# A change to a kernel

A Trainium2 kernel in Tile for eight cores. Each change is traced through the code before it is run; then its result is given, and at the end why.

## The inputs

From the reference program:

~~~python
kernel_name = 'mk_conv_seq_d2_conv_nhwc64_677f05'
~~~

The reference program's inputs, by name, type and shape, before any split over the cores:

~~~text
x: bfloat16 [4, 256, 256, 64]
L0_conv_g1: bfloat16 [64]
L0_conv_b1: bfloat16 [64]
L0_conv_g2: bfloat16 [64]
L0_conv_b2: bfloat16 [64]
L0_conv_w_te: bfloat16 [64, 128]
L0_conv_b_te: bfloat16 [128]
L0_conv_w_fc: bfloat16 [256, 256]
L0_conv_b_fc: bfloat16 [256]
L0_conv_w_tp: bfloat16 [128, 64]
L0_conv_b_tp: bfloat16 [64]
L0_conv_w_fe: bfloat16 [64, 128]
L0_conv_b_fe: bfloat16 [128]
L0_conv_w_dw: bfloat16 [3, 3, 1, 128]
L0_conv_b_dw: bfloat16 [128]
L0_conv_w_fp: bfloat16 [128, 64]
L0_conv_b_fp: bfloat16 [64]
L1_conv_w_real: bfloat16 [64, 128, 128]
L1_conv_w_imag: bfloat16 [64, 128, 128]
~~~

## The kernel

This version passes the check below.

~~~python
import numpy as np
import ml_dtypes
from concourse import mybir, bass
from concourse.libnrt import PhysicalAddress, get_dma_mask_from_physical, logical_to_physical_core_id
from concourse.kernels.custom_comms.operand import DstId, remote_transfer
BF = mybir.dt.bfloat16
F32 = mybir.dt.float32
ALU = mybir.AluOpType
AF = mybir.ActivationFunctionType
N = 256
TWO_PI = 2.0 * np.pi
def input_shard_spec():
    return {
        "x": (("core_a", "core_b"), None, None, None),
        "L1_conv_w_real": (("core_a", "core_b", "hbm"), None, None),
        "L1_conv_w_imag": (("core_a", "core_b", "hbm"), None, None),
    }
def parity_consts(p):
    n = np.arange(N)
    j = np.arange(64)
    hf = []
    for pp in (1 - p, p):
        ang = TWO_PI * np.outer(n, 2 * j + pp) / N
        m = np.concatenate([np.cos(ang), -np.sin(ang)], axis=1)
        if pp == 0:
            m[:, 0] = 1.0
            m[:, 64] = (-1.0) ** n
        hf.append(m)
    perm = np.concatenate([n[0::2], n[1::2]])
    wrow = (n + 128 * p) % N
    m = n[:128]
    sg = 1 - 2 * p
    ev, od = TWO_PI * np.outer(m, n[0::2]) / N, TWO_PI * np.outer(m, n[1::2]) / N
    ce, se, co, so = np.cos(ev), np.sin(ev), sg * np.cos(od), sg * np.sin(od)
    r1, r2, i1, i2 = (np.zeros((N, 258)) for _ in range(4))
    if p == 0:
        q = np.arange(128)
        a = TWO_PI * np.outer(n, q) / N
        r1[:, :128], i1[:, :128] = np.cos(a), -np.sin(a)
        r2[:, 128:256], i2[:, 128:256] = np.cos(a), -np.sin(a)
        r1[:, 256] = (-1.0) ** n
        r2[:, 257] = (-1.0) ** n
    else:
        a = TWO_PI * np.outer(n, n) / N
        r1[:, :256], r2[:, :256] = np.cos(a), np.sin(a)
        i1[:, :256], i2[:, :256] = -np.sin(a), np.cos(a)
    r1, r2, i1, i2 = (v[wrow] for v in (r1, r2, i1, i2))
    muu, muv, mvu, mvv = (np.zeros((258, N)) for _ in range(4))
    if p == 0:
        for k in range(1, 128):
            muu[k, k] += 0.5
            mvv[k, k] += 0.5
            muu[k, N - k] += 0.5
            mvv[k, N - k] += -0.5
            muv[128 + k, k] += -0.5
            mvu[128 + k, k] += 0.5
            muv[128 + k, N - k] += 0.5
            mvu[128 + k, N - k] += 0.5
        muu[0, 0] = 0.5
        muu[256, 128] = 0.5
        mvu[128, 0] = 0.5
        mvu[257, 128] = 0.5
    else:
        muu[:256] = np.eye(N)
        mvv[:256] = np.eye(N)
    muu, muv, mvu, mvv = (v[:, perm] for v in (muu, muv, mvu, mvv))
    w0 = 128 * p
    win = np.concatenate([(w0 - 1 + np.arange(130)) % N, (w0 + 127 + np.arange(130)) % N])
    a = TWO_PI * np.outer(n, win) / N
    ic, is_ = np.cos(a)[perm] / N, np.sin(a)[perm] / N
    ih = []
    for pp in (p, 1 - p):
        a = TWO_PI * np.outer(2 * j + pp, n) / N
        m = np.concatenate([np.cos(a), -np.sin(a)], axis=0) / N
        if pp == 0:
            m[0] = 1.0 / N
            m[64] = (-1.0) ** n / N
        ih.append(m)
    mask = np.ones((128, 2))
    mask[:, p] = 0.0
    ind = {}
    for name, left, right in (("first", p == 0, False), ("last", False, p == 1), ("mid", False, False)):
        t = np.zeros((73, N))
        for dy in range(3):
            for dx in range(3):
                row = t[dy * 3 + dx]
                if dy == 0:
                    row[0] = 1
                if dy == 2:
                    row[N - 1] = 1
                if (dx == 0 and left) or (dx == 2 and right):
                    row[:] = 1
        t[64:73] = t[:9]
        ind[name] = t
    delta = np.zeros((1, 258))
    dlt = np.zeros((1, 128))
    if p == 0:
        delta[0, 0] = 1.0
        dlt[0, 0] = float(N * N)
    return dict(hfo=hf[0], hf=hf[1], ce=ce, se=se, co=co, so=so, r1=r1, r2=r2, i1=i1, i2=i2, muu=muu, muv=muv, mvu=mvu, mvv=mvv, ic=ic, is_=is_, ih0=ih[0],
                ih1=ih[1], mask=mask, ind_first=ind["first"], ind_last=ind["last"],
                ind_mid=np.tile(ind["mid"][:, [0, N - 1]], (1, 2)), delta=delta, dlt=dlt)
def common_consts():
    n = np.arange(N)
    c = {"ident": np.eye(128)}
    cc = np.eye(64) - 1.0 / 64
    c["cc2"] = np.concatenate([cc, cc], axis=1)
    ma = np.zeros((N, N))
    for t in range(N):
        for d in range(-12, 13):
            ma[t, min(max(t + d, 0), N - 1)] += 1.0 / 25
    f = np.exp(-1j * TWO_PI * np.outer(np.arange(128), n) / N) @ (np.eye(N) - ma)
    c["rfa"] = np.concatenate([f.real, f.imag], axis=1)
    c["rfb"] = np.concatenate([-f.imag, f.real], axis=1)
    k = np.arange(128)
    ir = 2 * np.cos(TWO_PI * np.outer(k, n) / N) / N
    ii = -2 * np.sin(TWO_PI * np.outer(k, n) / N) / N
    ir[0], ii[0] = 1.0 / N, 0.0
    c["irr"], c["iri"] = ir, ii
    c["mat"] = ma.T
    return c
class Packed:
    def __init__(self, mats):
        self.at, blocks, off = {}, [], 0
        for name, m in mats.items():
            rows, cols = m.shape
            places = []
            for r in range(0, rows, 128):
                b = np.zeros((128, cols))
                part = m[r:r + 128]
                b[: part.shape[0]] = part
                blocks.append(b)
                places.append((off, part.shape[0]))
                off += cols
            self.at[name] = (places, cols)
        self.cols = off
        self.data = np.concatenate(blocks, axis=1).astype(ml_dtypes.bfloat16)
    def get(self, tile, name, part=0, c0=0, c1=None):
        places, cols = self.at[name]
        off, rows = places[part]
        c1 = cols if c1 is None else c1
        return tile[0:rows, off + c0:off + c1]
NAMES_H = ("hfo", "hf")
NAMES_B = ("ce", "se", "co", "so", "r1", "r2", "i1", "i2", "muu", "muv", "mvu", "mvv", "ic", "is_", "delta", "dlt")
NAMES_C = ("ih0", "ih1", "mask", "ind_first", "ind_last", "ind_mid")
def arm_route(arm, r):
    lg = arm.logical - arm.logical % 8 + r
    phys = logical_to_physical_core_id(lg, arm.node_id_4 & 1, trn_type="TRN2")
    return PhysicalAddress.from_phys(phys), get_dma_mask_from_physical(arm.pa.phys, phys)
def arrivals_at_0(arm):
    tot = 0
    for r in range(1, 8):
        lg = arm.logical - arm.logical % 8 + r
        phys = logical_to_physical_core_id(lg, arm.node_id_4 & 1, trn_type="TRN2")
        tot += bin(get_dma_mask_from_physical(phys, arm.pa.phys)).count("1")
    return tot
def halves(mask):
    es = [e for e in range(16) if mask >> e & 1]
    h = len(es) // 2
    return sum(1 << e for e in es[:h]), sum(1 << e for e in es[h:])
KB = 1024
def kernel(tc, ins, outs):
    nc = tc.nc
    out = outs[0]
    x = ins["x"]
    W = {k.replace("L0_conv_", ""): v for k, v in ins.items()}
    POOL = mybir.EngineType.Pool
    V, A, G, T, S = nc.vector, nc.scalar, nc.gpsimd, nc.tensor, nc.sync
    pcs = [parity_consts(p) for p in range(2)]
    pb = [Packed({k: pc[k] for k in NAMES_B}) for pc in pcs]
    ph = [Packed({k: pc[k] for k in NAMES_H}) for pc in pcs]
    pcc = [Packed({k: pc[k] for k in NAMES_C}) for pc in pcs]
    cm = common_consts()
    pm = Packed({k: cm[k] for k in ("ident", "cc2")})
    pa = Packed({k: cm[k] for k in ("rfa", "rfb", "irr", "iri", "mat")})
    d_b = nc.inline_tensor(np.stack([q.data for q in pb]), name="par_b")
    d_c = nc.inline_tensor(np.stack([q.data for q in pcc]), name="par_c")
    d_h = nc.inline_tensor(np.stack([q.data for q in ph]), name="par_h")
    d_m = nc.inline_tensor(pm.data, name="com_m")
    d_a = nc.inline_tensor(pa.data, name="com_a")
    PB, PC, PH = pb[0], pcc[0], ph[0]
    a_all = nc.dram_tensor("a_all", [8, 128, 4096], BF)
    par = S.partition_id() % 2
    with (
        tc.sbuf_pool(name="cst", bufs=1) as cst,
        tc.sbuf_pool(name="big", bufs=1) as big,
    ):
        up = lambda v: v + -v % 32
        O_X, O_UV, O_A = 0, 0, 0
        O_GO, O_GR, O_GS = 48 * KB, 64 * KB, 80 * KB
        O_LN1 = 96 * KB
        O_FZ, O_GT = 96 * KB, 110 * KB
        O_X1 = 122 * KB
        O_AP = O_X1
        O_CB = up(O_X1 + 33280)
        O_RECV = up(O_CB + 2 * PB.cols)
        O_END = up(O_RECV + 4 * 4160)
        O_P = 64 * KB
        O_X2, O_O = 64 * KB, 80 * KB
        O_S = up(O_P + 33280)
        O_NRM = O_S + 2 * 8800
        O_RING = O_CB
        O_TREE = O_END
        O_GD = O_TREE + 6 * KB
        assert O_NRM + 8192 <= O_X1
        fixed = lambda shape, name, off, dt=BF: big.tile(shape, dt, name=name, offset=off)
        ring = [fixed([128, 7, 512], f"ring{q}", O_RING + q * 7 * KB) for q in range(4)]
        recv = [fixed([128, 130, 16], f"recv{q}", O_RECV + q * 4160) for q in range(4)]
        xs = [fixed([128, 128, 64], f"x{h}", O_X + h * 16 * KB) for h in range(2)]
        go = fixed([128, 64, 128], "go", O_GO)
        gr = fixed([128, 64, 128], "gr", O_GR)
        gs = fixed([128, 64, 128], "gs", O_GS)
        cbt = fixed([128, PB.cols], "cbt", O_CB)
        hft = fixed([128, PH.cols], "hft", O_GT + 2 * KB)
        par_a = A.partition_id() % 2
        for half in range(2):
            for h in range(2):
                eng, pr_ = (S, par) if h == 0 else (A, par_a)
                eng.dma_start(out=xs[h][:, half * 64:half * 64 + 64, :],
                              in_=x[0, h * 128:h * 128 + 128, bass.ds(pr_ * 128 + half * 64, 64), :])
        S.dma_start(out=hft[:], in_=d_h[bass.ds(par, 1), :, :].rearrange("o p f -> (o p) f"))
        cmt = cst.tile([128, pm.cols], BF, name="cmt")
        S.dma_start(out=cmt[:], in_=d_m[:, :])
        cct = cst.tile([128, PC.cols], BF, name="cct")
        cat = fixed([128, pa.cols], "cat", O_AP)
        S.dma_start(out=cat[:], in_=d_a[:, :])
        wri = [fixed([128, 8, 128], f"wri{i}", O_AP + 2 * pa.cols + i * 2 * KB) for i in range(2)]
        S.dma_start(out=wri[0][:], in_=ins["L1_conv_w_real"][:, :, :].rearrange("c m k -> m c k"))
        S.dma_start(out=wri[1][:], in_=ins["L1_conv_w_imag"][:, :, :].rearrange("c m k -> m c k"))
        O_Q = O_AP + 2 * pa.cols + 4 * KB
        O_AL = O_Q + 2 * KB
        assert O_AL + 8 * KB <= O_CB, O_AL
        aloc = fixed([128, 2, 8, 256], "aloc", O_AL)
        def col(name, n):
            t = cst.tile([n, 1], BF, name="c_" + name)
            S.dma_start(out=t[:], in_=W[name][:].rearrange("(p o) -> p o", o=1))
            return t
        g1, b1, g2, b2 = (col(k, 64) for k in ("g1", "b1", "g2", "b2"))
        b_te, b_dw = col("b_te", 128), col("b_dw", 128)
        w_te = fixed([64, 128], "w_te", O_AP + 24320)
        S.dma_start(out=w_te[:], in_=W["w_te"][:, :])
        w_fe = fixed([64, 128], "w_fe", O_AP + 24576)
        S.dma_start(out=w_fe[:], in_=W["w_fe"][:, :])
        w_fc = fixed([128, 2, 256], "w_fc", O_AP + 23296)
        S.dma_start(out=w_fc[:], in_=W["w_fc"][:, :].rearrange("(a p) n -> p a n", p=128))
        w_tp = cst.tile([128, 2, 64], BF, name="w_tp")
        S.dma_start(out=w_tp[:, 0, :], in_=W["w_tp"][:, :])
        w_fp = cst.tile([128, 64], BF, name="w_fp")
        S.dma_start(out=w_fp[:], in_=W["w_fp"][:, :])
        b_fc = cst.tile([128, 2], BF, name="b_fc")
        S.dma_start(out=b_fc[:], in_=W["b_fc"][:].rearrange("(a p) -> p a", p=128))
        b_tp = cst.tile([1, 64], BF, name="b_tp")
        S.dma_start(out=b_tp[:], in_=W["b_tp"][:].rearrange("(o c) -> o c", o=1))
        b_fp = cst.tile([128, 64], BF, name="b_fp")
        S.dma_start(out=b_fp[:], in_=W["b_fp"][:].partition_broadcast(128))
        w_dwb = fixed([128, 9, 128], "w_dwb", O_AP + 18944)
        S.dma_start(out=w_dwb[:], in_=W["w_dw"][:, :, :, :].rearrange("a b o c -> (a b o) c").partition_broadcast(128))
        w_dw9 = fixed([128, 128], "w_dw9", O_AP + 21248)
        V.memset(w_dw9[:], 0.0)
        for lo in (0, 64):
            S.dma_start(out=w_dw9[lo:lo + 9, :], in_=W["w_dw"][:, :, :, :].rearrange("a b o c -> (a b o) c"))
        b_fe9 = fixed([128, 128], "b_fe9", O_AP + 21504)
        S.dma_start(out=b_fe9[:], in_=W["b_fe"][:].partition_broadcast(128))
        S.dma_start(out=cbt[:], in_=d_b[bass.ds(par, 1), :, :].rearrange("o p f -> (o p) f"))
        S.dma_start(out=cct[:], in_=d_c[bass.ds(par, 1), :, :].rearrange("o p f -> (o p) f"))
        ident = pm.get(cmt, "ident")
        cc2 = pm.get(cmt, "cc2")
        with tc.collective(replica_groups=[list(range(8))], shared_outs=[a_all[:, :, :]] + [r[:] for r in recv] + [gr[:]],
                           sems=7) as cc:
            def rsum(xv, nn, shp, o1, o2, tagname):
                t1 = fixed([128] + shp + [32], "t1" + tagname, o1)
                V.tensor_tensor(out=t1[:], in0=xv(0, 32), in1=xv(32, 64), op=ALU.add)
                ix = (slice(None),) * (1 + len(shp))
                t2 = fixed([128] + shp + [16], "t2" + tagname, o2)
                V.tensor_tensor(out=t2[:], in0=t1[ix + (slice(0, 16),)], in1=t1[ix + (slice(16, 32),)], op=ALU.add)
                return t2
            def rstd(s1, s2, shp, eps, r2, v):
                V.scalar_tensor_tensor(out=v[:], in0=s1[:], scalar=-1.0 / 64, in1=s1[:], op0=ALU.mult, op1=ALU.mult)
                V.tensor_tensor(out=v[:], in0=v[:], in1=s2[:], op=ALU.add)
                V.tensor_scalar(out=v[:], in0=v[:], scalar1=1.0 / 64, scalar2=eps, op0=ALU.mult, op1=ALU.add)
                A.activation(out=v[:], in_=v[:], func=AF.Sqrt)
                V.reciprocal(out=v[:], in_=v[:])
                ix = (slice(None),) * (1 + len(shp))
                V.tensor_copy(out=r2[:], in_=v[ix + (None,)].to_broadcast([128] + shp + [2]))
            EPS = 1e-3
            for half in range(2):
                for h in range(2):
                    nm = f"_{half}{h}"
                    xt = xs[h]
                    wsl = slice(half * 64, half * 64 + 64)
                    xv = lambda a, b: xt[:, wsl, a:b]
                    sq = fixed([128, 64, 64], "sq" + nm, O_LN1)
                    A.activation(out=sq[:], in_=xt[:, wsl, :], func=AF.Square)
                    s1 = fixed([128, 64], "s1" + nm, O_GT + 4 * KB + h * 256, F32)
                    s2 = fixed([128, 64], "s2" + nm, O_GT + 4 * KB + 512 + h * 256, F32)
                    ta = rsum(xv, 64, [64], O_LN1 + 8 * KB, O_LN1 + 12 * KB, "a" + nm)
                    V.tensor_reduce(out=s1[:], in_=ta[:], axis=mybir.AxisListType.X, op=ALU.add)
                    tb = rsum(lambda a, b: sq[:, :, a:b], 64, [64], O_GO, O_GO + 4 * KB, "b" + nm)
                    V.tensor_reduce(out=s2[:], in_=tb[:], axis=mybir.AxisListType.X, op=ALU.add)
                    r2 = fixed([128, 64, 2], "r2" + nm, O_GT + 5 * KB + h * 256)
                    rstd(s1, s2, [64], EPS, r2, fixed([128, 64], "v" + nm, O_GT + 5 * KB + 512 + h * 256, F32))
                    v4 = xt[:, wsl, :].rearrange("p w (a b) -> p w a b", b=2)
                    last = V.tensor_tensor(out=v4, in0=v4, in1=r2[:, :, None, :].to_broadcast([128, 64, 32, 2]), op=ALU.mult)
            with tc.psum_pool(name="ps_a", bufs=1, reuse_waits="tile") as ps:
                for c in range(8):
                    pq = ps.tile([128, 512], F32, name=f"pq{c}", tag="pq", bufs=2)
                    T.matmul(pq[:], lhsT=wri[0][:, c, :], rhs=pa.get(cat, "rfa"), start=True, stop=False)
                    T.matmul(pq[:], lhsT=wri[1][:, c, :], rhs=pa.get(cat, "rfb"), start=False, stop=True)
                    q = fixed([128, 2, 256], f"q{c}", O_Q + (c % 2) * KB)
                    A.copy(out=q[:].rearrange("p a b -> p (a b)"), in_=pq[:])
                    pf = ps.tile([128, 2, 256], F32, name=f"pf{c}", tag="pq", bufs=2)
                    for tt in range(2):
                        T.matmul(pf[:, tt, :], lhsT=ident, rhs=pa.get(cat, "mat", tt), start=True, stop=False)
                        T.matmul(pf[:, tt, :], lhsT=q[:, 0, tt * 128:tt * 128 + 128], rhs=pa.get(cat, "irr"), start=False, stop=False)
                        T.matmul(pf[:, tt, :], lhsT=q[:, 1, tt * 128:tt * 128 + 128], rhs=pa.get(cat, "iri"), start=False, stop=True)
                    A.copy(out=aloc[:, :, c, :], in_=pf[:])
                for side, (nm, dst) in enumerate((("hfo", gs), ("hf", go))):
                    for c4 in range(16):
                        pt = ps.tile([128, 4, 2, 64], F32, name=f"ph{side}{c4}", tag="ph", bufs=4)
                        for ci in range(4):
                            c = c4 * 4 + ci
                            for h in range(2):
                                T.matmul(pt[:, ci, :, :], lhsT=xs[h][:, :, c], rhs=PH.get(hft, nm, h), start=h == 0, stop=h == 1)
                        for ri in range(2):
                            d = dst[:, :, ri * 64 + c4 * 4:ri * 64 + c4 * 4 + 4].rearrange("p s c -> p c s")
                            if ri:
                                V.tensor_copy(out=d, in_=pt[:, :, ri, :])
                            else:
                                A.copy(out=d, in_=pt[:, :, ri, :])
                    if side == 0:
                        for hh in range(2):
                            ss = slice(hh * 32, hh * 32 + 32)
                            for arm in tc.SwitchCoreId([POOL], n=256):
                                pa_, mask = arm_route(arm, (arm.logical % 8) ^ 1)
                                assert mask == 0xFFFF
                                cc.remote_dma_fused([remote_transfer(
                                    dst_ids=[DstId(rid=pa_.rid, pnc=pa_.pnc)], dma_engine_mask=mask, remote_sem=cc.sems[5 + hh].sem,
                                    src=gs[:, ss].rearrange("p s f -> p (s f)"), dst=gr[:, ss].rearrange("p s f -> p (s f)"))])
            inc = cc.remote_dma_broadcast_einops(a_all[:, :, :], aloc[:].rearrange("p a c t -> p (a c t)"), remote_sem=cc.sems[0],
                                                 repeat="R p f -> S R p f")
            for hh in range(2):
                cc.wait_inc(cc.sems[5 + hh], 16, acquire=[gr[:, hh * 32:hh * 32 + 32]])
            cc.wait_inc(cc.sems[0], inc, acquire=[a_all[:, :, :]])
            with tc.issue_after(last.ins):
                with tc.psum_pool(name="ps_w", bufs=1) as ps:
                    gte = fixed([64, 128], "gte", O_AP + 24832)
                    V.tensor_scalar(out=gte[:], in0=w_te[:], scalar1=g1[:, 0:1], scalar2=None, op0=ALU.mult)
                    gfe = fixed([64, 128], "gfe", O_AP + 25088)
                    V.tensor_scalar(out=gfe[:], in0=w_fe[:], scalar1=g2[:, 0:1], scalar2=None, op0=ALU.mult)
                    p0 = ps.tile([128, 512], F32, name="pw0")
                    T.matmul(p0[:, 0:64], lhsT=gte[:], rhs=cc2[:, 0:64], start=True, stop=True)
                    et = fixed([128, 64], "et", O_AP + 25344)
                    V.tensor_copy(out=et[:], in_=p0[:, 0:64])
                    p1 = ps.tile([128, 512], F32, name="pw1")
                    T.matmul(p1[0:64, 0:256], lhsT=et[:], rhs=w_fc[:, 0, :], start=True, stop=True)
                    T.matmul(p1[64:128, 0:256], lhsT=et[:], rhs=w_fc[:, 1, :], start=True, stop=True)
                    wpm = cst.tile([128, 2, 256], BF, name="wpm")
                    V.tensor_copy(out=wpm[:, 0, :], in_=p1[:, 0:256])
                    V.tensor_copy(out=wpm[0:64, 1, :], in_=p1[0:64, 0:256])
                    V.tensor_scalar(out=wpm[64:128, 1, :], in0=p1[64:128, 0:256], scalar1=-1.0, scalar2=None, op0=ALU.mult)
                    p2 = ps.tile([128, 512], F32, name="pw2")
                    T.matmul(p2[:, 0:1], lhsT=w_te[:], rhs=b1[:], start=True, stop=True)
                    bte = cst.tile([128, 1], BF, name="bte")
                    V.tensor_tensor(out=bte[:], in0=p2[:, 0:1], in1=b_te[:], op=ALU.add)
                    p3 = ps.tile([128, 512], F32, name="pw3")
                    T.matmul(p3[0:1, 0:256], lhsT=bte[:], rhs=w_fc[:, 0, :], start=True, stop=True)
                    bdc = cst.tile([1, 256], BF, name="bdc")
                    V.tensor_scalar(out=bdc[:], in0=p3[0:1, 0:256], scalar1=float(N * N), scalar2=None, op0=ALU.mult)
                    bfc = cst.tile([128, 2], F32, name="bfc")
                    V.tensor_copy(out=bfc[:], in_=b_fc[:])
                    V.tensor_scalar(out=w_tp[:, 1, :], in0=w_tp[:, 0, :], scalar1=-1.0, scalar2=None, op0=ALU.mult)
                    p4 = ps.tile([128, 512], F32, name="pw4")
                    T.matmul(p4[:, 0:128], lhsT=cc2[0:64, :], rhs=gfe[:], start=True, stop=True)
                    e2 = fixed([128, 128], "e2", O_AP + 21760, F32)
                    V.tensor_copy(out=e2[:], in_=p4[:, 0:128])
                    wc = cst.tile([128, 3, 3, 128], BF, name="wc")
                    for kind, (lo, hi) in enumerate(((0, 1), (1, 2), (2, 0))):
                        for dy in range(3):
                            V.tensor_tensor(out=wc[0:64, kind, dy, :], in0=e2[0:64, :], in1=w_dwb[0:64, dy * 3 + lo, :], op=ALU.mult)
                            V.tensor_tensor(out=wc[64:128, kind, dy, :], in0=e2[64:128, :], in1=w_dwb[64:128, dy * 3 + hi, :], op=ALU.mult)
                    p5 = ps.tile([128, 512], F32, name="pw5")
                    b2x = fixed([64, 128], "b2x", O_AP + 23040)
                    V.tensor_copy(out=b2x[:], in_=b2[:, 0:1].to_broadcast([64, 128]))
                    T.matmul(p5[:, 0:128], lhsT=b2x[:], rhs=w_fe[:], start=True, stop=True)
                    bp9 = fixed([128, 128], "bp9", O_AP + 22272, F32)
                    V.tensor_tensor(out=bp9[:], in0=p5[:, 0:128], in1=b_fe9[:], op=ALU.add)
                    wb9 = fixed([128, 128], "wb9", O_AP + 22784)
                    V.tensor_tensor(out=wb9[:], in0=bp9[:], in1=w_dw9[:], op=ALU.mult)
                    corr = cst.tile([128, 128], BF, name="corr")
                    V.tensor_scalar(out=corr[:], in0=wb9[:], scalar1=-1.0, scalar2=None, op0=ALU.mult)
                    ones = cst.tile([64, 1], BF, name="ones")
                    V.memset(ones[:], 1.0)
                    p6 = ps.tile([128, 512], F32, name="pw6")
                    T.matmul(p6[:, 0:1], lhsT=wb9[0:64, :], rhs=ones[:], start=True, stop=True)
                    dbias = cst.tile([128, 1], F32, name="dbias")
                    V.tensor_tensor(out=dbias[:], in0=p6[:, 0:1], in1=b_dw[:], op=ALU.add)
            x1 = fixed([128, 2, 130, 64], "x1", O_X1)
            parx = S.partition_id() % 2
            for tt in range(2):
                rows = slice(tt * 128, tt * 128 + 128)
                S.dma_start(out=x1[:, tt, 0:1, :], in_=x[0, rows, bass.ds(parx * 127, 1), :])
                S.dma_start(out=x1[:, tt, 1:129, :], in_=x[0, rows, bass.ds(parx * 128, 128), :])
                S.dma_start(out=x1[:, tt, 129:130, :], in_=x[0, rows, bass.ds(parx * 127 + 128, 1), :])
            uv = fixed([128, 2, 64, 3, 64], "uv", O_UV)
            uvx = cst.tile([128, 3, 2, 64], BF, name="uvx")
            groups = [[0]] + [list(range(s, min(s + 2, 64))) for s in range(1, 64, 2)]
            gts = {}
            def butterfly(s8):
                g = fixed([128, 2, 8, 192], f"gt{s8}", O_GT + (s8 % 2) * 6 * KB)
                ss = slice(s8 * 8, s8 * 8 + 8)
                for i, op in enumerate((ALU.add, ALU.subtract)):
                    V.tensor_tensor(out=g[:, i, :, 0:128], in0=go[:, ss], in1=gr[:, ss], op=op)
                V.tensor_scalar(out=g[:, :, :, 128:192], in0=g[:, :, :, 0:64], scalar1=-1.0, scalar2=None, op0=ALU.mult)
                gts[s8] = g
            with tc.psum_pool(name="ps_b", bufs=1, reuse_waits="tile") as ps:
                for gi, grp in enumerate(groups):
                    first = grp == [0]
                    npos = 258 if first else 256 * len(grp)
                    pf = ps.tile([128, 512], F32, name=f"pF{gi}", tag="pF", bufs=2)
                    if first:
                        for wt in range(2):
                            st, sp = wt == 0, wt == 1
                            src = (go, gr)[wt]
                            gre, gim = src[:, 0, 0:64], src[:, 0, 64:128]
                            T.matmul(pf[0:64, 0:258], lhsT=gre, rhs=PB.get(cbt, "r1", wt), start=st, stop=False)
                            T.matmul(pf[0:64, 0:258], lhsT=gim, rhs=PB.get(cbt, "r2", wt), start=False, stop=sp)
                        for wt in range(2):
                            st, sp = wt == 0, wt == 1
                            src = (go, gr)[wt]
                            gre, gim = src[:, 0, 0:64], src[:, 0, 64:128]
                            T.matmul(pf[64:128, 0:258], lhsT=gre, rhs=PB.get(cbt, "i1", wt), start=st, stop=False)
                            T.matmul(pf[64:128, 0:258], lhsT=gim, rhs=PB.get(cbt, "i2", wt), start=False, stop=sp)
                    else:
                        for si, s in enumerate(grp):
                            if s // 8 not in gts:
                                butterfly(s // 8)
                            for i, (cn, sn) in enumerate((("ce", "se"), ("co", "so"))):
                                o = pf[:, si * 256 + i * 128:si * 256 + i * 128 + 128]
                                T.matmul(o, lhsT=gts[s // 8][:, i, s % 8, 0:128], rhs=PB.get(cbt, cn), start=True, stop=False)
                                T.matmul(o, lhsT=gts[s // 8][:, i, s % 8, 64:192], rhs=PB.get(cbt, sn), start=False, stop=True)
                    f = fixed([128, 512], f"f{gi}", O_FZ + (gi % 4) * KB)
                    V.tensor_copy(out=f[:, 0:npos], in_=pf[:, 0:npos])
                    zs = []
                    for ri in range(2):
                        z = ps.tile([128, 2, 512], F32, name=f"pz{gi}{ri}", tag="pz", bufs=2)
                        for sg in range(2):
                            T.matmul(z[:, sg, 0:npos], lhsT=wpm[:, sg, ri * 128:ri * 128 + 128], rhs=f[:, 0:npos], start=True, stop=not first)
                            if first:
                                T.matmul(z[:, sg, 0:npos], lhsT=bdc[0:1, ri * 128:ri * 128 + 128], rhs=PB.get(cbt, "delta"), start=False, stop=True)
                        zb = fixed([128, 2, 512], f"z{gi}{ri}", O_FZ + 4 * KB + ((gi * 2 + ri) % 5) * 2 * KB)
                        A.activation(out=zb[:, :, 0:npos], in_=z[:, :, 0:npos], func=AF.Gelu, bias=bfc[:, ri:ri + 1])
                        zs.append(zb)
                    if first:
                        pu = ps.tile([128, 3, 2, 64], F32, name="pu0", tag="pu", bufs=2)
                        for kt in range(3):
                            m = 128 if kt < 2 else 2
                            for ri in range(2):
                                for sg in range(2):
                                    T.matmul(pu[0:m, kt, ri, :], lhsT=zs[ri][:, sg, kt * 128:kt * 128 + m],
                                             rhs=w_tp[:, sg if ri else 0, :], start=sg == 0, stop=sg == 1)
                        V.tensor_copy(out=uvx[:, 0:2], in_=pu[:, 0:2])
                        V.tensor_copy(out=uvx[0:2, 2], in_=pu[0:2, 2])
                        pu2 = ps.tile([128, 2, 2, 64], F32, name="pu1", tag="pu", bufs=2)
                        for kt in range(2):
                            for ri, (mu, mv) in enumerate((("muu", "muv"), ("mvu", "mvv"))):
                                seq = [(mu, qt, 0) for qt in range(3)] + [(mv, qt, 1) for qt in range(3)]
                                extra = kt == 0 and ri == 0
                                for i, (m, qt, which) in enumerate(seq):
                                    kk = 128 if qt < 2 else 2
                                    T.matmul(pu2[:, kt, ri, :], lhsT=PB.get(cbt, m, qt, kt * 128, kt * 128 + 128), rhs=uvx[0:kk, qt, which, :],
                                             start=i == 0, stop=i == 5 and not extra)
                                if extra:
                                    T.matmul(pu2[:, kt, ri, :], lhsT=PB.get(cbt, "dlt"), rhs=b_tp[:], start=False, stop=True)
                        for kt in range(2):
                            V.tensor_copy(out=uv[:, kt, :, 1:3, 0].rearrange("p c r -> p r c"), in_=pu2[:, kt])
                    else:
                        ns = len(grp)
                        pu = ps.tile([128, 2, 2, 2, 64], F32, name=f"pu{gi}", tag="pu", bufs=2)
                        for si in range(ns):
                            for kt in range(2):
                                for ri in range(2):
                                    for sg in range(2):
                                        T.matmul(pu[:, kt, si, ri, :], lhsT=zs[ri][:, sg, si * 256 + kt * 128:si * 256 + kt * 128 + 128],
                                                 rhs=w_tp[:, sg if ri else 0, :], start=sg == 0, stop=sg == 1)
                        for kt in range(2):
                            V.tensor_copy(out=uv[:, kt, :, 1:3, grp[0]:grp[0] + ns].rearrange("p c r s -> p s r c"), in_=pu[:, kt, 0:ns])
            pt_ = [fixed([128, 2, 130, 16], f"pp{q}", O_P + q * 8320) for q in range(4)]
            with tc.psum_pool(name="ps_b2", bufs=1, reuse_waits="tile") as ps:
                for q in range(4):
                    for kt in range(2):
                        V.tensor_scalar(out=uv[:, kt, q * 16:q * 16 + 16, 0, :], in0=uv[:, kt, q * 16:q * 16 + 16, 2, :], scalar1=-1.0,
                                        scalar2=None, op0=ALU.mult)
                    for ci in range(16):
                        c = q * 16 + ci
                        pp = ps.tile([128, 512], F32, name=f"pi{c}", tag="pi", bufs=6)
                        for kt in range(2):
                            T.matmul(pp[:, 0:260], lhsT=uv[:, kt, c, 1:3, :].rearrange("p a b -> p (a b)"), rhs=PB.get(cbt, "ic", kt),
                                     start=kt == 0, stop=False)
                            T.matmul(pp[:, 0:260], lhsT=uv[:, kt, c, 0:2, :].rearrange("p a b -> p (a b)"), rhs=PB.get(cbt, "is_", kt),
                                     start=False, stop=kt == 1)
                        src = pp[:, 0:260].rearrange("p (a b) -> p a b", a=2)
                        if c % 2:
                            V.tensor_copy(out=pt_[q][:, :, :, ci], in_=src)
                        else:
                            A.copy(out=pt_[q][:, :, :, ci], in_=src)
                    for arm in tc.SwitchCoreId([POOL], n=256):
                        pa_, mask = arm_route(arm, (arm.logical % 8) ^ 1)
                        assert mask == 0xFFFF
                        cc.remote_dma_fused([remote_transfer(
                            dst_ids=[DstId(rid=pa_.rid, pnc=pa_.pnc)], dma_engine_mask=mask, remote_sem=cc.sems[1 + q].sem,
                            src=pt_[q][:, 1].rearrange("p a b -> p (a b)"), dst=recv[q][:].rearrange("p a b -> p (a b)"))])
                    cc.wait_inc(cc.sems[1 + q], 16, acquire=[recv[q][:]])
        at = fixed([128, 8, 2, 8, 256], "at", O_A)
        for r in range(8):
            S.dma_start(out=at[:, r].rearrange("p a c t -> p (a c t)"), in_=a_all[r, :, :])
        with tc.psum_pool(name="ps_c", bufs=1, reuse_waits="tile") as ps:
            def spectrum_to_x1(c0, c1):
                nn = (c1 - c0) * 16
                for tt in range(2):
                    for q in range(4):
                        pm_ = ps.tile([128, 512], F32, name=f"px{c0}{tt}{q}", tag="m", bufs=4)
                        T.matmul(pm_[:, 0:nn], lhsT=PC.get(cct, "ih0", 0, tt * 128, tt * 128 + 128),
                                 rhs=pt_[q][:, 0, c0:c1, :].rearrange("p a b -> p (a b)"), start=True, stop=False)
                        T.matmul(pm_[:, 0:nn], lhsT=PC.get(cct, "ih1", 0, tt * 128, tt * 128 + 128),
                                 rhs=recv[q][:, c0:c1, :].rearrange("p a b -> p (a b)"), start=False, stop=True)
                        xv = x1[:, tt, c0:c1, q * 16:q * 16 + 16]
                        V.tensor_tensor(out=xv, in0=pm_[:, 0:nn].rearrange("p (a b) -> p a b", b=16), in1=xv, op=ALU.add)
            subs = [(0, 2), (2, 34), (34, 66), (66, 98), (98, 130)]
            for c0, c1 in subs:
                spectrum_to_x1(c0, c1)
            st_tiles = []
            for k in range(4):
                st = fixed([128, 17, 258], f"st{k}", O_S + (k % 2) * 8800)
                V.memset(st[:, :, 0:1], 0.0)
                V.memset(st[:, :, 257:258], 0.0)
                if k:
                    V.tensor_copy(out=st[:, 0, 1:257], in_=st_tiles[-1][:, 16, 1:257])
                st_tiles.append(st)
                for c0, c1 in (subs[:2] if k == 0 else subs[k + 1:k + 2]):
                    n = c1 - c0
                    nrm = fixed([128, 2, n, 64], f"nrm{c0}", O_NRM)
                    for tt in range(2):
                        A.activation(out=nrm[:, tt], in_=x1[:, tt, c0:c1, :], func=AF.Square)
                    s1 = cst.tile([128, 2, n], F32, name=f"u1_{c0}", tag="u1", bufs=2)
                    s2 = cst.tile([128, 2, n], F32, name=f"u2_{c0}", tag="u2", bufs=2)
                    ta = rsum(lambda a, b: x1[:, :, c0:c1, a:b], 0, [2, n], O_TREE, O_TREE + 4 * KB, f"c{c0}")
                    V.tensor_reduce(out=s1[:], in_=ta[:], axis=mybir.AxisListType.X, op=ALU.add)
                    tb = rsum(lambda a, b: nrm[:, :, :, a:b], 0, [2, n], O_TREE, O_TREE + 4 * KB, f"d{c0}")
                    V.tensor_reduce(out=s2[:], in_=tb[:], axis=mybir.AxisListType.X, op=ALU.add)
                    r2 = cst.tile([128, 2, n, 2], BF, name=f"rr{c0}", tag="rr", bufs=2)
                    rstd(s1, s2, [2, n], EPS, r2, cst.tile([128, 2, n], F32, name=f"v2_{c0}", tag="v2", bufs=2))
                    if c0 == 0:
                        V.tensor_scalar(out=r2[:, :, 0, :], in0=r2[:, :, 0, :], scalar1=PC.get(cct, "mask", 0, 0, 1), scalar2=None, op0=ALU.mult)
                    if c1 == 130:
                        V.tensor_scalar(out=r2[:, :, n - 1, :], in0=r2[:, :, n - 1, :], scalar1=PC.get(cct, "mask", 0, 1, 2), scalar2=None, op0=ALU.mult)
                    for tt in range(2):
                        V.tensor_tensor(out=nrm[:, tt].rearrange("p w (a b) -> p w a b", b=2),
                                        in0=x1[:, tt, c0:c1, :].rearrange("p w (a b) -> p w a b", b=2),
                                        in1=r2[:, tt, :, None, :].to_broadcast([128, n, 32, 2]), op=ALU.mult)
                    base = c0 // 2 - 16 * k
                    for pr in range(0, n // 2, 2):
                        np_ = min(2, n // 2 - pr)
                        pt = ps.tile([128, 2, 256], F32, name=f"pt{c0}{pr}", tag="m", bufs=4)
                        for i in range(np_):
                            for tt in range(2):
                                T.matmul(pt[:, i, tt * 128:tt * 128 + 128],
                                         lhsT=nrm[:, tt, (pr + i) * 2:(pr + i) * 2 + 2, :].rearrange("p a b -> p (a b)"), rhs=ident,
                                         start=True, stop=True)
                        A.copy(out=st[:, base + pr:base + pr + np_, 1:257], in_=pt[:, 0:np_, :])
                x2 = fixed([128, 2, 64, 32], f"x2_{k}", O_X2 + (k % 2) * 8 * KB)
                for g in range(8):
                    s0 = 2 * g
                    pc_ = ps.tile([128, 2, 2, 256], F32, name=f"pc{k}{g}", tag="cv", bufs=2)
                    for dy in range(3):
                        T.matmul(pc_[:, 0], lhsT=wc[:, 0, dy, :], rhs=st[:, s0:s0 + 2, dy:dy + 256], start=dy == 0, stop=False)
                    for dy in range(3):
                        T.matmul(pc_[:, 1], lhsT=wc[:, 1, dy, :], rhs=st[:, s0 + 1:s0 + 3, dy:dy + 256], start=dy == 0, stop=False)
                    for dy in range(3):
                        T.matmul(pc_[:, 0], lhsT=wc[0:64, 2, dy, :], rhs=st[0:64, s0 + 1:s0 + 3, dy:dy + 256], start=False, stop=False)
                        T.matmul(pc_[:, 1], lhsT=wc[64:128, 2, dy, :], rhs=st[64:128, s0:s0 + 2, dy:dy + 256], start=False, stop=False)
                    def tab(nm, xy, width):
                        at0 = PC.at[nm][0][0][0]
                        return cct[64 * xy:64 * xy + 64, at0:at0 + width]
                    for xy in range(2):
                        cr = corr[64 * xy:64 * xy + 64, :]
                        mid = tab("ind_mid", xy, 4).rearrange("p (a b) -> p a b", a=2)
                        edge = lambda ap: ap[:, :, 0:256:255]
                        if (k, g, xy) == (0, 0, 0):
                            T.matmul(pc_[:, 0, 0, :], lhsT=cr, rhs=tab("ind_first", 0, 256), start=False, stop=False)
                            T.matmul(edge(pc_[:, 0, 1:2]), lhsT=cr, rhs=mid[:, 0:1], start=False, stop=True)
                        elif (k, g, xy) == (3, 7, 1):
                            T.matmul(pc_[:, 1, 1, :], lhsT=cr, rhs=tab("ind_last", 1, 256), start=False, stop=False)
                            T.matmul(edge(pc_[:, 1, 0:1]), lhsT=cr, rhs=mid[:, 0:1], start=False, stop=True)
                        else:
                            T.matmul(edge(pc_[:, xy]), lhsT=cr, rhs=mid, start=False, stop=True)
                    gd = fixed([128, 2, 2, 256], f"gd{k}{g}", O_GD + ((k * 8 + g) % 3) * 2 * KB)
                    A.activation(out=gd[:], in_=pc_[:], func=AF.Gelu, bias=dbias[:, 0:1])
                    pf = ps.tile([128, 2, 4, 64], F32, name=f"pp{k}{g}", tag="m", bufs=4)
                    for tt in range(2):
                        for sl in range(2):
                            for xy in range(2):
                                T.matmul(pf[:, tt, sl * 2 + xy, :], lhsT=gd[:, xy, sl, tt * 128:tt * 128 + 128], rhs=w_fp[:], start=True, stop=True)
                    idx = 32 * k + 1 + 4 * g
                    V.tensor_tensor(out=x2[:, :, :, g * 4:g * 4 + 4].rearrange("p t c n -> p t n c"), in0=pf[:], in1=x1[:, :, idx:idx + 4, :], op=ALU.add)
                o = fixed([128, 2, 32, 64], f"o{k}", O_O + (k % 2) * 8 * KB)
                for tp in range(2):
                    for cg in range(4):
                        pl = ps.tile([128, 16, 32], F32, name=f"pl{k}{tp}{cg}", tag="m", bufs=4)
                        for ci in range(16):
                            c = cg * 16 + ci
                            for tt in range(2):
                                T.matmul(pl[:, ci, :], lhsT=at[:, c // 8, tt, c % 8, tp * 128:tp * 128 + 128], rhs=x2[:, tt, c, :], start=tt == 0, stop=tt == 1)
                        V.tensor_tensor(out=o[:, tp, :, cg * 16:cg * 16 + 16].rearrange("p n c -> p c n"), in0=pl[:],
                                        in1=b_fp[:, cg * 16:cg * 16 + 16, None].to_broadcast([128, 16, 32]), op=ALU.add)
                for tp in range(2):
                    S.dma_start(out=out[0, tp * 128:tp * 128 + 128, k * 32:k * 32 + 32, :], in_=o[:, tp])
                for j in range(8):
                    tp, q = j // 4, j % 4
                    buf = ring[j % 4]
                    with tc.collective(replica_groups=[list(range(8))], shared_outs=[buf[:]], sems=1, stream=j % 4, alternate_barrier_sems=True) as cc:
                        for arm in tc.SwitchCoreId([POOL], n=256):
                            me = arm.logical % 8
                            if me:
                                pa_, mask = arm_route(arm, 0)
                                cc.remote_dma_fused([remote_transfer(
                                    dst_ids=[DstId(rid=pa_.rid, pnc=pa_.pnc)], dma_engine_mask=mask, remote_sem=cc.sems[0].sem,
                                    src=o[:, tp, q * 8:q * 8 + 8, :].rearrange("p a b -> p (a b)"),
                                    dst=buf[:, me // 2 if me % 2 else 3 + me // 2, :])])
                            else:
                                cc.wait_entry_barrier(synchronizes=[buf[:]])
                                cc.wait_inc(cc.sems[0], arrivals_at_0(arm), acquire=[buf[:]])
                                n0 = k * 32 + q * 8
                                ov = out[:, tp * 128:tp * 128 + 128, :, :].rearrange("b t n c -> t b n c")
                                G.dma_start(out=ov[:, :, 128 + n0:128 + n0 + 8, :], in_=buf[:, 0:4, :].rearrange("p b (n c) -> p b n c", c=64))
                                G.dma_start(out=ov[:, 1:4, n0:n0 + 8, :], in_=buf[:, 4:7, :].rearrange("p b (n c) -> p b n c", c=64))
~~~

## The check

Each version is built for the chip and then run in the instruction-level simulator with its race detector on. The run must end, and the outputs must be finite and agree with the reference within bounds. A version can fail by a data race, a semaphore race, a deadlock, NaN or inf, wrong values, a read of memory that it has not written, or a refusal by the build. The simulator fills memory that was never written with NaN and refuses most reads of bytes that still belong to an earlier tile. Tile gives a tile its slot at its first write; tiles of one tag take their slots in the order in which the code first writes them, while other ready work may be reordered; a deadlock over slots is found when the kernel is built.

## Change 1, to the kernel above

~~~diff
--- before.py
+++ after.py
@@ -267,9 +267,9 @@
         cc2 = pm.get(cmt, "cc2")
         with tc.collective(replica_groups=[list(range(8))], shared_outs=[a_all[:, :, :]] + [r[:] for r in recv] + [gr[:]],
                            sems=7) as cc:
-            def rsum(xv, nn, shp, o1, o2, tagname):
+            def rsum(xv, nn, shp, o1, o2, tagname, eng=V):
                 t1 = fixed([128] + shp + [32], "t1" + tagname, o1)
-                V.tensor_tensor(out=t1[:], in0=xv(0, 32), in1=xv(32, 64), op=ALU.add)
+                eng.tensor_tensor(out=t1[:], in0=xv(0, 32), in1=xv(32, 64), op=ALU.add)
                 ix = (slice(None),) * (1 + len(shp))
                 t2 = fixed([128] + shp + [16], "t2" + tagname, o2)
                 V.tensor_tensor(out=t2[:], in0=t1[ix + (slice(0, 16),)], in1=t1[ix + (slice(16, 32),)], op=ALU.add)
@@ -289,58 +289,18 @@
                     xt = xs[h]
                     wsl = slice(half * 64, half * 64 + 64)
                     xv = lambda a, b: xt[:, wsl, a:b]
-                    sq = fixed([128, 64, 64], "sq" + nm, O_LN1)
+                    sq = fixed([128, 64, 64], "sq" + nm, O_LN1 if h else O_GS)
                     A.activation(out=sq[:], in_=xt[:, wsl, :], func=AF.Square)
                     s1 = fixed([128, 64], "s1" + nm, O_GT + 4 * KB + h * 256, F32)
                     s2 = fixed([128, 64], "s2" + nm, O_GT + 4 * KB + 512 + h * 256, F32)
-                    ta = rsum(xv, 64, [64], O_LN1 + 8 * KB, O_LN1 + 12 * KB, "a" + nm)
+                    ta = rsum(xv, 64, [64], O_GR + h * 4 * KB, O_GR + 8 * KB + h * 4 * KB, "a" + nm, G)
                     V.tensor_reduce(out=s1[:], in_=ta[:], axis=mybir.AxisListType.X, op=ALU.add)
-                    tb = rsum(lambda a, b: sq[:, :, a:b], 64, [64], O_GO, O_GO + 4 * KB, "b" + nm)
+                    tb = rsum(lambda a, b: sq[:, :, a:b], 64, [64], O_GO + h * 8 * KB, O_GO + h * 8 * KB + 4 * KB, "b" + nm)
                     V.tensor_reduce(out=s2[:], in_=tb[:], axis=mybir.AxisListType.X, op=ALU.add)
                     r2 = fixed([128, 64, 2], "r2" + nm, O_GT + 5 * KB + h * 256)
                     rstd(s1, s2, [64], EPS, r2, fixed([128, 64], "v" + nm, O_GT + 5 * KB + 512 + h * 256, F32))
                     v4 = xt[:, wsl, :].rearrange("p w (a b) -> p w a b", b=2)
                     last = V.tensor_tensor(out=v4, in0=v4, in1=r2[:, :, None, :].to_broadcast([128, 64, 32, 2]), op=ALU.mult)
-            with tc.psum_pool(name="ps_a", bufs=1, reuse_waits="tile") as ps:
-                for c in range(8):
-                    pq = ps.tile([128, 512], F32, name=f"pq{c}", tag="pq", bufs=2)
-                    T.matmul(pq[:], lhsT=wri[0][:, c, :], rhs=pa.get(cat, "rfa"), start=True, stop=False)
-                    T.matmul(pq[:], lhsT=wri[1][:, c, :], rhs=pa.get(cat, "rfb"), start=False, stop=True)
-                    q = fixed([128, 2, 256], f"q{c}", O_Q + (c % 2) * KB)
-                    A.copy(out=q[:].rearrange("p a b -> p (a b)"), in_=pq[:])
-                    pf = ps.tile([128, 2, 256], F32, name=f"pf{c}", tag="pq", bufs=2)
-                    for tt in range(2):
-                        T.matmul(pf[:, tt, :], lhsT=ident, rhs=pa.get(cat, "mat", tt), start=True, stop=False)
-                        T.matmul(pf[:, tt, :], lhsT=q[:, 0, tt * 128:tt * 128 + 128], rhs=pa.get(cat, "irr"), start=False, stop=False)
-                        T.matmul(pf[:, tt, :], lhsT=q[:, 1, tt * 128:tt * 128 + 128], rhs=pa.get(cat, "iri"), start=False, stop=True)
-                    A.copy(out=aloc[:, :, c, :], in_=pf[:])
-                for side, (nm, dst) in enumerate((("hfo", gs), ("hf", go))):
-                    for c4 in range(16):
-                        pt = ps.tile([128, 4, 2, 64], F32, name=f"ph{side}{c4}", tag="ph", bufs=4)
-                        for ci in range(4):
-                            c = c4 * 4 + ci
-                            for h in range(2):
-                                T.matmul(pt[:, ci, :, :], lhsT=xs[h][:, :, c], rhs=PH.get(hft, nm, h), start=h == 0, stop=h == 1)
-                        for ri in range(2):
-                            d = dst[:, :, ri * 64 + c4 * 4:ri * 64 + c4 * 4 + 4].rearrange("p s c -> p c s")
-                            if ri:
-                                V.tensor_copy(out=d, in_=pt[:, :, ri, :])
-                            else:
-                                A.copy(out=d, in_=pt[:, :, ri, :])
-                    if side == 0:
-                        for hh in range(2):
-                            ss = slice(hh * 32, hh * 32 + 32)
-                            for arm in tc.SwitchCoreId([POOL], n=256):
-                                pa_, mask = arm_route(arm, (arm.logical % 8) ^ 1)
-                                assert mask == 0xFFFF
-                                cc.remote_dma_fused([remote_transfer(
-                                    dst_ids=[DstId(rid=pa_.rid, pnc=pa_.pnc)], dma_engine_mask=mask, remote_sem=cc.sems[5 + hh].sem,
-                                    src=gs[:, ss].rearrange("p s f -> p (s f)"), dst=gr[:, ss].rearrange("p s f -> p (s f)"))])
-            inc = cc.remote_dma_broadcast_einops(a_all[:, :, :], aloc[:].rearrange("p a c t -> p (a c t)"), remote_sem=cc.sems[0],
-                                                 repeat="R p f -> S R p f")
-            for hh in range(2):
-                cc.wait_inc(cc.sems[5 + hh], 16, acquire=[gr[:, hh * 32:hh * 32 + 32]])
-            cc.wait_inc(cc.sems[0], inc, acquire=[a_all[:, :, :]])
             with tc.issue_after(last.ins):
                 with tc.psum_pool(name="ps_w", bufs=1) as ps:
                     gte = fixed([64, 128], "gte", O_AP + 24832)
@@ -394,6 +354,46 @@
                     T.matmul(p6[:, 0:1], lhsT=wb9[0:64, :], rhs=ones[:], start=True, stop=True)
                     dbias = cst.tile([128, 1], F32, name="dbias")
                     V.tensor_tensor(out=dbias[:], in0=p6[:, 0:1], in1=b_dw[:], op=ALU.add)
+            with tc.psum_pool(name="ps_a", bufs=1, reuse_waits="tile") as ps:
+                for c in range(8):
+                    pq = ps.tile([128, 512], F32, name=f"pq{c}", tag="pq", bufs=2)
+                    T.matmul(pq[:], lhsT=wri[0][:, c, :], rhs=pa.get(cat, "rfa"), start=True, stop=False)
+                    T.matmul(pq[:], lhsT=wri[1][:, c, :], rhs=pa.get(cat, "rfb"), start=False, stop=True)
+                    q = fixed([128, 2, 256], f"q{c}", O_Q + (c % 2) * KB)
+                    A.copy(out=q[:].rearrange("p a b -> p (a b)"), in_=pq[:])
+                    pf = ps.tile([128, 2, 256], F32, name=f"pf{c}", tag="pq", bufs=2)
+                    for tt in range(2):
+                        T.matmul(pf[:, tt, :], lhsT=ident, rhs=pa.get(cat, "mat", tt), start=True, stop=False)
+                        T.matmul(pf[:, tt, :], lhsT=q[:, 0, tt * 128:tt * 128 + 128], rhs=pa.get(cat, "irr"), start=False, stop=False)
+                        T.matmul(pf[:, tt, :], lhsT=q[:, 1, tt * 128:tt * 128 + 128], rhs=pa.get(cat, "iri"), start=False, stop=True)
+                    A.copy(out=aloc[:, :, c, :], in_=pf[:])
+                for side, (nm, dst) in enumerate((("hfo", gs), ("hf", go))):
+                    for c4 in range(16):
+                        pt = ps.tile([128, 4, 2, 64], F32, name=f"ph{side}{c4}", tag="ph", bufs=4)
+                        for ci in range(4):
+                            c = c4 * 4 + ci
+                            for h in range(2):
+                                T.matmul(pt[:, ci, :, :], lhsT=xs[h][:, :, c], rhs=PH.get(hft, nm, h), start=h == 0, stop=h == 1)
+                        for ri in range(2):
+                            d = dst[:, :, ri * 64 + c4 * 4:ri * 64 + c4 * 4 + 4].rearrange("p s c -> p c s")
+                            if ri:
+                                V.tensor_copy(out=d, in_=pt[:, :, ri, :])
+                            else:
+                                A.copy(out=d, in_=pt[:, :, ri, :])
+                    if side == 0:
+                        for hh in range(2):
+                            ss = slice(hh * 32, hh * 32 + 32)
+                            for arm in tc.SwitchCoreId([POOL], n=256):
+                                pa_, mask = arm_route(arm, (arm.logical % 8) ^ 1)
+                                assert mask == 0xFFFF
+                                cc.remote_dma_fused([remote_transfer(
+                                    dst_ids=[DstId(rid=pa_.rid, pnc=pa_.pnc)], dma_engine_mask=mask, remote_sem=cc.sems[5 + hh].sem,
+                                    src=gs[:, ss].rearrange("p s f -> p (s f)"), dst=gr[:, ss].rearrange("p s f -> p (s f)"))])
+            inc = cc.remote_dma_broadcast_einops(a_all[:, :, :], aloc[:].rearrange("p a c t -> p (a c t)"), remote_sem=cc.sems[0],
+                                                 repeat="R p f -> S R p f")
+            for hh in range(2):
+                cc.wait_inc(cc.sems[5 + hh], 16, acquire=[gr[:, hh * 32:hh * 32 + 32]])
+            cc.wait_inc(cc.sems[0], inc, acquire=[a_all[:, :, :]])
             x1 = fixed([128, 2, 130, 64], "x1", O_X1)
             parx = S.partition_id() % 2
             for tt in range(2):
@@ -403,7 +403,8 @@
                 S.dma_start(out=x1[:, tt, 129:130, :], in_=x[0, rows, bass.ds(parx * 127 + 128, 1), :])
             uv = fixed([128, 2, 64, 3, 64], "uv", O_UV)
             uvx = cst.tile([128, 3, 2, 64], BF, name="uvx")
-            groups = [[0]] + [list(range(s, min(s + 2, 64))) for s in range(1, 64, 2)]
+            groups = [list(range(s, min(s + 2, 64))) for s in range(1, 64, 2)]
+            groups.insert(16, [0])
             gts = {}
             def butterfly(s8):
                 g = fixed([128, 2, 8, 192], f"gt{s8}", O_GT + (s8 % 2) * 6 * KB)
@@ -511,8 +512,11 @@
                             src=pt_[q][:, 1].rearrange("p a b -> p (a b)"), dst=recv[q][:].rearrange("p a b -> p (a b)"))])
                     cc.wait_inc(cc.sems[1 + q], 16, acquire=[recv[q][:]])
         at = fixed([128, 8, 2, 8, 256], "at", O_A)
-        for r in range(8):
-            S.dma_start(out=at[:, r].rearrange("p a c t -> p (a c t)"), in_=a_all[r, :, :])
+        gate = cst.tile([128, 16], BF, name="gate")
+        behind = S.dma_start(out=gate[:], in_=recv[3][:, 0, :])
+        with tc.issue_after(behind.ins):
+            for r in range(8):
+                S.dma_start(out=at[:, r].rearrange("p a c t -> p (a c t)"), in_=a_all[r, :, :])
         with tc.psum_pool(name="ps_c", bufs=1, reuse_waits="tile") as ps:
             def spectrum_to_x1(c0, c1):
                 nn = (c1 - c0) * 16
~~~

### Trace

1. The hunks, in order.
 - `rsum` gains `eng=V`; only its first add uses it.
 - In the layer-norm loop, `sq` goes to `O_LN1 if h else O_GS`. The a-tree goes to `O_GR + h * 4 * KB` and `O_GR + 8 * KB + h * 4 * KB` with engine `G`. The b-tree goes to `O_GO + h * 8 * KB` and 4 KB above.
 - The `ps_a` block, with the exchange of `gs` into `gr`, the broadcast into `a_all` and their waits, moves behind the `ps_w` block.
 - `groups` starts with `[1, 2]`, and `[0]` is inserted at index 16.
 - A new tile `gate` is filled by a DMA from `recv[3][:, 0, :]`, and the eight `at` loads are put behind that DMA with `issue_after`.

2. `eng`. The later calls (`f"c{c0}"`, `f"d{c0}"`) pass no engine and keep `V`. On GpSimd the add reads `xt` and writes `t1`, both bf16 in SBUF. The Trainium skill bars GpSimd from PSUM, and no operand here is in PSUM. The second add stays on `V` and reads `t1`, a cross-engine dependency tracked through the tile. Legal.

3. Byte ranges of the new scratch. `sq` is 64*64*2 = 8 KB: 80..88 KB for h=0 and 96..104 KB for h=1. `t1` is 4 KB and `t2` is 2 KB.
 - The a-tree `t1` takes 64..68 (h=0) and 68..72 (h=1). Its `t2` takes 72..74 and 76..78.
 - The b-tree `t1` takes 48..52 and 56..60. Its `t2` takes 52..54 and 60..62.
 - `go` covers 48..64, `gr` 64..80, `gs` 80..96.
 - `hft` is at 112..113 KB and `s1` starts at 114 KB, both untouched.

4. Does scratch in `go` and `gs` collide with those tiles? Both are first written in the `ps_a` block (`A.copy(out=d, ...)`, `V.tensor_copy(out=d, ...)`), later in code than all scratch. Their slots follow the release of the scratch tiles, whose last readers are the `tensor_reduce` and the `t2` adds. The second trip (half=1) reuses the same offsets after the first trip's readers. Closed by the first writes of `gs` and `go` being later in code.

5. Does the same hold for `gr`? No local compute line writes `gr`. It is named in `shared_outs=[a_all[:, :, :]] + [r[:] for r in recv] + [gr[:]]` at the `with tc.collective(...)` line, then as `dst=gr[:, ss]`, then in `wait_inc(..., acquire=[gr[...]])`. The collective opens before the layer-norm loop. Entering it offers `gr` to the other cores: the ready signal tells a peer that these bytes may be written. The scratch `t1a_00` at 64 KB is first written after that entry.

6. Was there scratch in an offered buffer before? The old a-tree lay at 104..110 KB, the old b-tree at 48..54 KB, and `sq` at 96..104 KB. None is inside 64..80 KB or in `recv`. The move into `O_GR` is therefore the first use by another tile of bytes in `shared_outs` between the entry and the acquire.

7. Slots, run by hand. If entry is the claim of `gr` as an output, `gr` owns 64..80 KB from there. `t1a_00` (64..68 KB) then needs `gr` released. The release depends on every accessor of `gr`: the two acquires on `cc.sems[5 + hh]`, the `butterfly` adds `in1=gr[:, ss]`, and the `[0]` group matmuls with `src = (go, gr)[wt]`.
 Those adds also read `go`, made by matmuls over `xs`. `xs` is normalised by `last`, which needs `r2`, then `s1`, then `ta`, then `t1a_00`. So `t1a_00` waits for the release of `gr`, and that release waits for `t1a_00`. The cycle lies within one core's program and depends on no timing.

8. The other reading: if entry claimed nothing, would the scratch be safe? The signal would then precede the scratch with nothing tying it to the `t1a` readers. A peer that finished its own layer-norm could send `gs` into this core's 64..80 KB while `V` reads `t1a_11`. The sender's wait covers the entry barrier only. That would be an unordered remote write. Only an entry signal held back until after the layer-norm scratch would be clean. The entry's internals are not printed, but the signal is placed by a `with` line that precedes the scratch.

9. The `ps_w` block ahead of `ps_a`. It uses seven one-bank PSUM tiles; `ps_a` uses 2+4 banks, in a later pool. Its SBUF scratch starts at `O_AP + 18944`. `pa.cols` is 512+512+256+256+512 = 2048, so `O_AL` is `O_AP` + 4096+4096+2048 = `O_AP` + 10240, and `aloc` ends at 18432. No overlap. Its inputs `w_te`, `w_fc`, `g1`, `cmt` are loaded above. The `x1` loads still follow both blocks in code. Closed.

10. The group order. The list has 32 groups (1..63), so `[0]` at 16 sits after `[31, 32]`. `gi` runs 0..32.
 - First trip `[1, 2]` builds `gt0`. `[7, 8]` builds `gt1`. `[15, 16]` builds `gt2` over `gt0`, last read at s=7. Later `[31, 32]` builds `gt4` over `gt2`, last read at s=23. The last group `[63]` is alone.
 - `[0]` reads `go[:, 0]` and `gr[:, 0]` directly; both stay live for later butterflies.
 - PSUM is 2 (`pF`) + 4 (`pz`) + 2 (`pu`) = 8 banks, unchanged. The column-0 `uv` write reaches other elements than the pairs. Closed.

11. `gate`. `recv[3]` is written by the peer and acquired through `cc.wait_inc(cc.sems[4], 16, acquire=[recv[3][:]])` before the DMA. `[128, 16]` matches `recv[3][:, 0, :]`. The `at` loads at 0..64 KB already wait for `uv` and `go`; the new edge is on the same queue behind a DMA whose input does not depend on `at`. `gate` has no reader, which is harmless. Closed.

12. Weighing. The regrouping, the moved block and the gate close. What remains is the a-tree inside `gr`, a buffer claimed at the collective's entry and used as scratch afterwards. The slot cycle of step 7 is certain on every schedule and would be met while the kernel is built. The remote race of step 8 is what would be left if entry did not claim the slot. The forecast is a deadlock over the bytes of `gr`, with a data race as second choice.

Verdict before the run: it deadlocks (chance of passing: 17 in 100).

### Result

The version deadlocked.

~~~text
concourse.bass_interp.DeadlockException: Deadlock detected!
Tile t1a_00_179 (needed by I-180, InstTensorTensor from kernel.py::272) is waiting for a slot of tag 'offset=65536 bytes=4096 bufs=1 align_bytes=32' of pool 'big' (bufs=1); live tiles on the bytes of that tag's free slots: gr_113.
Tile t1a_01_202 (needed by I-203, InstTensorTensor from kernel.py::272) is waiting for a slot of tag 'offset=69632 bytes=4096 bufs=1 align_bytes=32' of pool 'big' (bufs=1); live tiles on the bytes of that tag's free slots: gr_113.
Tile s2_10_224 (needed by I-234, InstTensorReduce from kernel.py::299) is waiting for a slot of tag 'offset=117248 bytes=256 bufs=1 align_bytes=32' of pool 'big' (bufs=1); all of that tag's slots are held by s2_00_178.
Tile ring0_102 (needed by I-4904, InstRemoteDMABroadcastHostgenTriggerAnt from kernel.py::624) is waiting for a slot of tag 'offset=158208 bytes=7168 bufs=1 align_bytes=32' of pool 'big' (bufs=1); live tiles on the bytes of that tag's free slots: cbt_115.
Tile s2_11_247 (needed by I-257, InstTensorReduce from kernel.py::299) is waiting for a slot of tag 'offset=117504 bytes=256 bufs=1 align_bytes=32' of pool 'big' (bufs=1); all of that tag's slots are held by s2_01_201.
If the tiles on a line above must be live at the same time, raise bufs= for their tag or give some of them another tag.
If tiles on the same bytes must be live at the same time, give one of them other bytes, for example with offset= or a larger ring window.
Core 0, ins I-182, InstTensorTensor from kernel.py::275 deadlocked waiting for instruction I-180, InstTensorTensor from kernel.py::272 to complete in instruction I-182
Core 0, ins I-183, InstTensorReduce from kernel.py::297 deadlocked waiting for instruction I-182, InstTensorTensor from kernel.py::275 to complete in instruction I-183
Core 0, ins I-191, InstTensorScalarPtr from kernel.py::278 deadlocked waiting for instruction I-183, InstTensorReduce from kernel.py::297 to complete in instruction I-191
[cut]
~~~

## Trying a fix

Step 7 found it: `t1a_00_179` (65536) and `t1a_01_202` (69632) wait on live `gr_113`. The `s2` and `ring0_102` lines likely follow; the message is cut. The a-tree needs bytes outside `shared_outs`: 88..94 KB and 104..110 KB are free and suit each `h`.

~~~diff
--- before.py
+++ after.py
@@ -294,5 +294,6 @@
                     s1 = fixed([128, 64], "s1" + nm, O_GT + 4 * KB + h * 256, F32)
                     s2 = fixed([128, 64], "s2" + nm, O_GT + 4 * KB + 512 + h * 256, F32)
-                    ta = rsum(xv, 64, [64], O_GR + h * 4 * KB, O_GR + 8 * KB + h * 4 * KB, "a" + nm, G)
+                    o_ta = (O_LN1 if h else O_GS) + 8 * KB
+                    ta = rsum(xv, 64, [64], o_ta, o_ta + 4 * KB, "a" + nm, G)
                     V.tensor_reduce(out=s1[:], in_=ta[:], axis=mybir.AxisListType.X, op=ALU.add)
                     tb = rsum(lambda a, b: sq[:, :, a:b], 64, [64], O_GO + h * 8 * KB, O_GO + h * 8 * KB + 4 * KB, "b" + nm)
~~~

The a-tree takes 88..94 KB for `h` 0 and 104..110 KB for `h` 1, above each `sq` and below `O_LN1` and `O_GT`. `gs` is first written after this scratch and is no shared output, so no claim precedes it. The first add stays on `G` and the two halves keep separate bytes. No space is added. The moved `ps_w` block, the regrouping or the gate could still hide a fault, but recounting found none. Chance of passing: 85 in 100.

The patched version passed the check.

The run confirms that moving the a-tree out of `gr` removes the deadlock; the patched version was not run on a chip. The patch cures the fault for the check and gives up no part of the change. The regrouping, the moved block and the gate were not tested alone. "the two halves keep separate bytes" holds for `h`; the two trips of `half` reuse them. The a-tree's earlier bytes, 104..110 KB, could serve both `h` values, at the cost of sharing.

## Why change 1 failed

The rule that decides the case comes from the message: a `fixed` tile gets its slot only when no other live tile holds those bytes. The message shows that `gr` was live. That the entry of the collective made it live follows from the code: Tile keeps the first writes of overlapping tiles placed by offset in program order, and before `t1a_00` only the `shared_outs=` of the `with` line uses `gr` after its allocation. The last readers of `gr` also need `go`, which is made from the normalised `xs`, so they wait for `t1a_00` in turn. Before the change the a-tree lay outside `gr` and `recv`, so its slots never waited for a buffer whose last readers need the layer norm.

On a chip. The build stops while the instructions are being ordered, so no program exists and nothing reaches a chip.

The trace in hindsight. The forecast was right. Step 7 decided it; it was conditional on entry claiming `gr`, and the result settles that `gr` was live before `t1a_00`. Step 8's remote race needed an unclaimed `gr`, and the patched version has no layer-norm scratch in `gr`.

Step 4's list of last readers is incomplete: `sq`, which lies in the bytes of `gs` for h=0, is last read by the first add of the b-tree, though its conclusion stands.

To carry over. When scratch of a Tile kernel is moved to a fixed offset inside an open collective, compare its bytes with every buffer in `shared_outs=`, and check whether that buffer's last reader depends on the scratch.
